# A change to a kernel

A Trainium2 kernel in raw Bass. Each change is traced through the code before it is run; then its result is given, and at the end why.

## The inputs

From the reference program:

~~~python
kernel_name = 'mk_gnn_preln_d4_gnn_r16_56ef97'
~~~

The reference program's inputs, by name, type and shape:

~~~text
x: float32 [3125, 128]
src: int32 [100000]
dst: int32 [100000]
edge_weight: float32 [100000]
L0_gnn_W_msg: float32 [2, 256, 256]
L0_gnn_b_msg: float32 [2, 256]
L0_gnn_W_ih: float32 [2, 384, 256]
L0_gnn_W_hh: float32 [2, 384, 128]
L0_gnn_b_ih: float32 [2, 384]
L0_gnn_b_hh: float32 [2, 384]
L1_gnn_W: float32 [128, 128]
L1_gnn_b: float32 [128]
L2_gnn_W_src: float32 [128, 128]
L2_gnn_b_src: float32 [128]
L2_gnn_W_dst: float32 [128, 128]
L2_gnn_b_dst: float32 [128]
L2_gnn_W_v: float32 [128, 128]
L2_gnn_b_v: float32 [128]
L3_gnn_W1: float32 [128, 128]
L3_gnn_b1: float32 [128]
L3_gnn_W_self: float32 [128, 128]
L3_gnn_W_neigh: float32 [128, 128]
L3_gnn_b_sage: float32 [128]
L3_gnn_W2: float32 [128, 128]
L3_gnn_b2: float32 [128]
~~~

## The kernel

This version passes the check below. Parts that the changes do not touch are left out, as marked.

~~~python
import concourse.bass as bass
from concourse import mybir
from contextlib import ExitStack
N = 3125
E = 100000
P = 128
F = 128
NBR = -(-N // P)
NB = 28
NG = NB // 4
TAIL = N - (NBR - 1) * P
TILE = 128
CT = 4
CE = CT * TILE
NC = 196
R = 4
IT = NC // R
EB = 7
TR = EB * P
# ... lines 20 to 24 left out
def build(nc, a, out):
# ... lines 26 to 28 left out
    with ctx:
        def sb(name, shape, dt=f32):
            return ctx.enter_context(nc.sbuf_tensor(name, shape, dt))
        def sem(name):
            return ctx.enter_context(nc.semaphore(name))
        def dram(name, shape, dt=f32):
            return nc.dram_tensor(name, shape, dt).ap()
        dst_rows = dram("dst_rows", (TR + 1, TILE), i32)
# ... lines 37 to 45 stand in the diff
        X = sb("X", [P, NB, F])
        AH = sb("AH", [P, NB, 2 * F])
        A = AH[:, :, 0:F]
        H = AH[:, :, F:2 * F]
        V = sb("V", [P, NB, F])
        HTx = sb("HTx", [P, NB * P + 1])
        HT = HTx[:, 0:NB * P]
        AT = V[:, :, :].rearrange("p b c -> p (b c)")
        VT = sb("VT", [P, NB * P])
# ... lines 55 to 61 stand in the diff
        ones = sb("ones", [P, P])
        dst_i, src_i, w_t, dst_f = (VT[:, k * TR:(k + 1) * TR].rearrange("p (b e) -> p b e", e=TILE) for k in range(4))
        dst_i, src_i = dst_i.bitcast(i32), src_i.bitcast(i32)
# ... lines 65 to 69 left out
        prev_f = sb("prev_f", [P, EB])
# ... lines 71 to 86 left out
        last_i = sb("last_i", [P, NB], i32)
        deg = sb("deg", [P, NB])
        has = sb("has", [P, NB])
# ... lines 90 to 93 left out
        mean = sb("mean", [P, NB])
        rstd = sb("rstd", [P, NB])
        tails = HTx[0:1, 0:2 * TR].rearrange("p (u t) -> p u t", u=2)
# ... lines 97 to 103 stand in the diff
        ST = sb("ST", [P, 2, CE])
        OSF = sb("OSF", [P, 2, CT, 2 * F])
        OS = OSF[:, :, :, 0:F]
        RB = sb("RB", [P, 2, CE + 1])
        D01 = sb("D01", [P, 2, 2 * CE])
        GZ = VT[:, 0:R * CE].rearrange("p (s k f) -> p s k f", s=R, f=F)
        HM = VT[:, R * CE:(R + 2) * CE].rearrange("p (s e) -> p s e", s=2)
        DN = HT[:, 0:2 * CE].rearrange("p (s e) -> p s e", s=2)
        sring = HT[:, 2 * CE:4 * CE].bitcast(bf16).rearrange("p (s e) -> p s e", s=R)
        M2 = sb("M2", [P, 2, 2, 512])
        Ee, NV = M2[:, 0, :, :], M2[:, 1, :, :]
        big = G[:, :, :, :].rearrange("p a b c -> p (a b c)")
        rgate = D01[:, 0, 0:512]
        omz = D01[:, 0, 512:1024]
        cand = D01[:, 1, 0:512]
        tnh = D01[:, 1, 512:1024]
        WN = big[:, 0:NWB * P].rearrange("p (b c) -> p b c", c=P)
        EV = big[:, 0:2 * 4 * 256].rearrange("p (s k c) -> p s k c", s=2, c=256)
        TF = M2[:, :, :, :].rearrange("p a b c -> p (a b c)")[:, 0:EB * F].rearrange("p (b f) -> p b f", f=F)
        P_t = V[:, 0:EB, :]
        lead = V[:, EB:2 * EB, :]
        fbc = V[:, 2 * EB:3 * EB, :]
        S_t = V[:, 3 * EB:4 * EB, :]
        rows_i = A.bitcast(i32)
        junk = H[:, 0:EB, :]
        head_t = H[:, EB:2 * EB, :]
        first_t = H[:, 3 * EB:4 * EB, :]
        src_f = H[:, 2 * EB:3 * EB, :]
        PS = ctx.enter_context(nc.psum_tensor("PS", [P, 8, 512], f32))
# ... lines 133 to 138 stand in the diff
        cst2 = sem("cst2")
        cst = sem("cst")
        pst = sem("pst")
# ... lines 142 to 147 left out
        lns = sem("lns")
        nstep = sem("nstep")
        tr = sem("tr")
# ... lines 151 to 157 stand in the diff
        mev = sem("mev")
        gr = sem("gr")
        gact = sem("gact")
        gdve = sem("gdve")
# ... lines 162 to 187 left out
        gld = [sem(f"gld{h}") for h in range(R)]
        gstaged = sem("gstaged")
# ... lines 190 to 204 stand in the diff
                with eng.Fori(1, IT) as i:
                    body(i, False)
# ... lines 207 to 210 left out
        def _(sp):
            for t in range(2):
                o = t * 13
# ... lines 214 to 222 stand in the diff
            for k, s in enumerate(("L1_gnn_W", "L3_gnn_W1", "L3_gnn_W_self", "L3_gnn_W_neigh", "L3_gnn_W2")):
                sp.dma_start(WD[:, k, :], a[s]).then_inc(ldw, 16)
            sp.dma_start(brow[0:1, B2:B2 + P], a["L3_gnn_b2"].rearrange("(o f) -> o f", o=1)).then_inc(ldw, 16)
            sp.dma_start(bcol[:, 0:1], a["L3_gnn_b1"].rearrange("(f o) -> f o", o=1)).then_inc(ldw, 16)
# ... lines 227 to 232 stand in the diff
                sp.dma_start(tile[0:FULL - nfull * P, nfull, :], a[name][nfull * P * TILE:FULL * TILE].rearrange("(p e) -> p e", e=TILE)).then_inc(ld, 16)
                sp.dma_start(tile[FULL - nfull * P:FULL - nfull * P + 1, nfull, 0:REST], a[name][FULL * TILE:E].rearrange("(o e) -> o e", o=1)).then_inc(ld, 16)
            sp.dma_start(X[:, 0:NBR - 1, :], a["x"][0:(NBR - 1) * P, :].rearrange("(j p) f -> p j f", p=P)).then_inc(ld, 16)
            sp.dma_start(X[0:TAIL, NBR - 1, :], a["x"][(NBR - 1) * P:N, :]).then_inc(ld, 16)
# ... lines 237 to 240 left out
            sp.dma_start(prev_i[:, :], dst_rows[0:TR, TILE - 1:TILE].rearrange("(b p) o -> p (b o)", p=P), allow_slow_non_contiguous=True).then_inc(prevld, 16)
# ... lines 242 to 248 left out
            def prefetch(h, chunk, mask):
                sp.dma_start(mring[:, h, :], mask[bass.ds(chunk * CE, CE)].partition_broadcast(P)).then_inc(mld[h], 16)
# ... lines 251 to 266 left out
            def att_pass():
# ... lines 268 to 271 left out
                def load(h, c):
                    at = bass.ds(c * CE, CE)
                    sp.dma_start(GZ[:, h, :, :], run_d[at, :].rearrange("(k e) f -> e k f", e=TILE)).then_inc(gld[h], 16)
                    sp.dma_start(mring[:, h, :], cut_d[at].partition_broadcast(P)).then_inc(gld[h], 16)
                    sp.dma_start(sring[:, h, :], seg_d[at].partition_broadcast(P)).then_inc(gld[h], 16)
                def store(q, c):
                    sp.wait_ge(ev, 3 * NC + c + 1)
                    sp.dma_start(frac_d[bass.ds(c * CE, CE), :].rearrange("(k e) f -> e k f", e=TILE), OSF[:, q, :, :]).then_inc(odma[q], 16)
                for h in range(R):
                    load(h, h)
                def body(i, first, last):
                    for h in range(R):
                        c = i * R + h
                        if not last:
# ... lines 286 to 291 left out
                    body(i, False, False)
                body(IT - 1, False, True)
# ... lines 294 to 308 stand in the diff
            nf = NC * CT // P
            for b in range(nf):
                sp.dma_start(at_tiles[b * P:(b + 1) * P, :], TF[:, b, :]).then_inc(zt, 16)
            sp.dma_start(at_tiles[nf * P:NC * CT, :], TF[0:NC * CT - nf * P, nf, :]).then_inc(zt, 16)
# ... lines 313 to 319 stand in the diff
            sp.wait_ge(osem, 1)
            sp.dma_start(out[0:(NBR - 1) * P, :].rearrange("(j p) f -> p j f", p=P), X[:, 0:NBR - 1, :]).then_inc(zsem, 16)
            sp.dma_start(out[(NBR - 1) * P:N, :], X[0:TAIL, NBR - 1, :]).then_inc(zsem, 16)
            sp.wait_ge(zsem, 32)
        @block.gpsimd
        def _(pool):
            pool.memset(ident[:, :], 0.0).then_inc(cst, 1)
            pool.memset(ones[:, :], 1.0).then_inc(cst, 1)
# ... lines 328 to 335 left out
            def rows_of(dest, table, idx, done):
                pool.indirect_dma_start(dest, None, table, bass.IndirectOffsetOnAxis(ap=idx, axis=0)).then_inc(done, 16)
# ... lines 338 to 345 left out
            def sum_pass(s, ntab):
                pool.wait_ge(tabst, ntab)
                def body(i, first):
                    for h in range(R):
                        pool.wait_ge(staged, s * (NC + R) + i * R + h + 1)
# ... lines 351 to 354 left out
            def att_pass():
                pool.wait_ge(mev, MEV_L2 + NG)
                for j in range(NBR):
                    pool.indirect_dma_start(run_d, bass.IndirectOffsetOnAxis(ap=head_i[:, j:j + 1], axis=0), V[:, j, :], None).then_inc(zsc, 16)
                pool.wait_ge(tabst, 64)
                for b in range(EB):
                    rows_of(TF[:, b, :], tab_d, tfirst_i[:, b:b + 1], tfg)
                for q in range(2):
                    pool.wait_ge(attst[q], 16 * ((NG + 1 - q) // 2))
                def body(i, first):
                    for h in range(R):
                        pool.wait_ge(gstaged, i * R + h + 1)
                        pool.sem_inc(turn, 1)
                        for k in range(CT):
                            rows_of(G[:, h, k, :], tab_sv, stage[:, h, k:k + 1], ggath[h])
                fori(pool, 1, body)
            def node_rows(p):
                for q in range(2):
# ... lines 373 to 381 stand in the diff
            node_rows(1)
            sum_pass(2, 48)
# ... lines 384 to 389 left out
        def _(pe):
            def turn4(bank, blocks):
                for k, b in enumerate(blocks):
# ... lines 393 to 414 stand in the diff
                b0 = 2 * (n % 2)
                for b in range(EB):
                    last = nc.tensor.transpose(PS[:, b0 + b // 4, (b % 4) * P:(b % 4 + 1) * P], tab[:, b, :], ident[:, :])
                last.then_inc(pst, 1)
            pe.wait_ge(setup, 6)
            for b in range(EB):
                last = nc.tensor.matmul(PS[:, 6 + b // 4, (b % 4) * P:(b % 4 + 1) * P], fbc[:, b, :], ident[:, :], start=True, stop=True)
            last.then_inc(pst, 1)
            pe.wait_ge(setup, 50)
            for u, t in enumerate((P_t, lead)):
                for b in range(EB):
                    last = nc.tensor.matmul(PS[0:1, 6 + b // 4, (b % 4) * P:(b % 4 + 1) * P] if u == 0 else PS[0:1, b // 4, (b % 4) * P:(b % 4 + 1) * P],
                                            t[:, b, P - 1:P], ident[:, :], start=True, stop=True)
            last.then_inc(pst, 1)
            pe.wait_ge(setup, 51)
            for b in range(EB):
                last = nc.tensor.matmul(PS[:, 6, b:b + 1], carry[0:1, b * P:(b + 1) * P], ones[0:1, 0:1], start=True, stop=True)
            last.then_inc(pst, 1)
            pe.wait_ge(setup, 101)
            pe.wait_ge(tre, 8)
            for j in range(NB):
                last = nc.tensor.matmul(PS[0:1, j // 4, (j % 4) * P:(j % 4 + 1) * P], cum[:, j:j + 1], ident[:, :], start=True, stop=True)
            last.then_inc(pst, 1)
            pe.wait_ge(setup, 103)
            for j in range(NB):
                last = nc.tensor.matmul(PS[:, 7, j:j + 1], degrow[0:1, j * P:(j + 1) * P], ones[0:1, 0:1], start=True, stop=True)
            last.then_inc(pst, 1)
            pe.wait_ge(segm, 1)
            for b in range(EB):
                last = nc.tensor.transpose(PS[:, b // 4, (b % 4) * P:(b % 4 + 1) * P], head_t[:, b, :], ident[:, :])
            last.then_inc(pst, 1)
            pe.wait_ge(setup, 104)
            def sum_pass(s, p, weighted):
                C = s * NC
                CA = p * NC
                def body(i, first):
                    for h in range(R):
# ... lines 452 to 458 left out
                        turn4(q, [G[:, h, k, 0:F] for k in range(CT)]).then_inc(xt, 1)
# ... lines 460 to 462 left out
                        turn4(2 + q, [ST[:, q, k * P:(k + 1) * P] for k in range(CT)]).then_inc(back, 1)
                fori(pe, s, body)
            def att_pass():
                pe.wait_ge(cst2, 2)
                def front(i, h, c, young):
# ... lines 468 to 472 left out
                    for k in range(CT):
                        o = PS[:, q, k * P:(k + 1) * P]
                        nc.tensor.matmul(o, G[:, h, k, 0:F], ident[:, :], start=True, stop=False)
                        last = nc.tensor.matmul(o, GZ[:, h, k, :], HM[:, q, k * P:(k + 1) * P], start=False, stop=True)
                    last.then_inc(ga, 1)
                def values(h, c, young):
# ... lines 479 to 481 left out
                    turn4(6 + q, [G[:, h, k, F:2 * F] for k in range(CT)]).then_inc(gv, 1)
                def turn_back(q, c, young):
                    pe.wait_ge(gback, GB * c + GB)
                    pe.wait_ge(ev, 3 * NC + c)
                    turn4(2, [ST[:, q, k * P:(k + 1) * P] for k in range(CT)])
                    turn4(3, [DN[:, q, k * P:(k + 1) * P] for k in range(CT)]).then_inc(back, 1)
# ... lines 488 to 508 left out
                turn_back((NC - 1) % 2, NC - 1, False)
            st = {"mm": 0, "gr": 0}
            for r in range(2):
                o = r * 13
                pe.wait_ge(h_ready, r + 1)
                turn_nodes(lambda b: H[:, b, :])
# ... lines 515 to 603 stand in the diff
            def take(dests):
                for d in dests:
                    n = state["tr"]
                    act.wait_ge(tr, n + 1)
# ... lines 608 to 616 stand in the diff
                act.wait_ge(lnv, n)
                nc.scalar.activation(rstd[:, 0:NBR], tmpn[:, 0:NBR], ACT.Sqrt).then_inc(lns, 1)
            def sum_pass(s, p, weighted):
                CA = p * NC
                def body(i, first):
                    for h in range(R):
                        c, q = i * R + h, h % 2
                        if weighted:
                            act.wait_ge(gath[h], 64 * (s * IT + i) + 64)
                            act.sem_inc(turn, 1)
                            for k in range(CT):
                                last = nc.scalar.activation(G[:, h, k, 0:F], G[:, h, k, 0:F], ACT.Copy, scale=w_e[:, bass.ds(c * CT + k, 1)])
                            last.then_inc(scaled, 1)
                        act.wait_ge(back, CA + c + 1)
                        if not (first and h < 2):
                            act.wait_ge(odma[q], 16 * (p * (NC // 2) + i * 2 + h // 2))
                        nc.scalar.activation(OS[:, q, :, :], PS[:, 2 + q, :].rearrange("p (k f) -> p k f", f=F), ACT.Copy).then_inc(ev, 1)
                fori(act, s, body)
            def att_pass():
                def fifth(q, c, young):
# ... lines 637 to 639 left out
                    nc.scalar.activation(Ee[:, q, :], PS[:, q, :], ACT.Copy, scale=0.2).then_inc(ge, 1)
                def take_out(q, c, k):
                    act.wait_ge(back, 3 * NC + c + 1)
                    act.wait_ge(odma[q], 16 * k)
                    for b, o in ((2, 0), (3, F)):
                        last = nc.scalar.activation(OSF[:, q, :, o:o + F], PS[:, b, :].rearrange("p (k f) -> p k f", f=F), ACT.Copy)
                    last.then_inc(ev, 1)
                def body(i, first, final):
                    for h in range(R):
# ... lines 649 to 656 left out
                        nc.scalar.activation(D01[:, q, CE:2 * CE], D01[:, q, CE:2 * CE], ACT.Exp).then_inc(gx, 1)
                        if not (first and h < 1):
                            take_out(1 - q, c - 1, 3 * (NC // 2) + i * 2 + (h + 1) // 2 - 1)
# ... lines 660 to 664 left out
                take_out((NC - 1) % 2, NC - 1, 4 * (NC // 2) - 1)
            ln_sqrt(1)
            for r in range(2):
# ... lines 668 to 693 stand in the diff
            assert state["mm"] == MEV_L1
            sum_pass(2, 2, True)
            ln_sqrt(3)
            take(groups(HT))
            for g in range(NG):
# ... lines 699 to 724 stand in the diff
            chain = {"n": 0}
            def step(ins):
                chain["n"] += 1
                ins.then_inc(nstep, 1)
                dve.wait_ge(nstep, chain["n"])
            v = nc.vector
            v.memset(dst_i[:, :, :], NONE)
            v.memset(src_i[:, :, :], 0)
# ... lines 733 to 738 stand in the diff
            step(v.memset(ST[:, :, :], 0.0))
            step(v.memset(RB[:, :, :], 0.0))
            dve.wait_ge(cleared, 4)
# ... lines 742 to 748 stand in the diff
            pv = PS[:, :, :].rearrange("p b c -> p (b c)")
            v.tensor_copy(src_e[:, :], pv[:, 0:TR]).then_inc(setup, 3)
            step(v.tensor_copy(identb[:, :], ident[:, :]))
            dve.wait_ge(prevld, 16)
            step(v.tensor_copy(prev_f[:, :], prev_i[:, :]))
            v.tensor_tensor(keep_t[:, :, 1:TILE], dst_f[:, :, 1:TILE], dst_f[:, :, 0:TILE - 1], ALU.is_equal)
            step(v.tensor_tensor(keep_t[:, :, 0], dst_f[:, :, 0], prev_f[:, :], ALU.is_equal))
            v.tensor_scalar(cut_t[:, :, :], keep_t[:, :, :], BIG, -BIG, ALU.mult, ALU.add).then_inc(setup, 1)
            v.tensor_copy(fbc, dst_f[:, :, 0:1].to_broadcast([P, EB, P])).then_inc(setup, 1)
            step(v.tensor_copy(nval[:, :], nval_i[:, :]))
            step(v.tensor_scalar(src_f, keep_t[:, :, :], -1.0, 1.0, ALU.mult, ALU.add))
# ... lines 760 to 765 left out
            v.tensor_scalar(head_t, head_t, -1.0, None, ALU.add).then_inc(segm, 1)
# ... lines 767 to 773 left out
            for b in range(EB):
                v.tensor_tensor_scan(P_t[:, b, :], keep_t[:, b, :], w_t[:, b, :], 0.0, ALU.mult, ALU.add)
                last = v.tensor_tensor_scan(lead[:, b, :], keep_t[:, b, :], zero[:, :], 1.0, ALU.mult, ALU.add)
            last.then_inc(setup, 43)
# ... lines 778 to 780 left out
            v.tensor_tensor_scan(carry[:, 1:TR + 1], tails[:, 1, :], tails[:, 0, :], 0.0, ALU.mult, ALU.add).then_inc(setup, 1)
            dve.wait_ge(pst, 5)
            step(v.tensor_copy(cprev[:, :], PS[:, 6, 0:EB]))
            for b in range(EB):
                last = v.scalar_tensor_tensor(S_t[:, b, :], lead[:, b, :], cprev[:, b:b + 1], P_t[:, b, :], ALU.mult, ALU.add)
            last.then_inc(setup, 49)
# ... lines 787 to 790 left out
            v.tensor_tensor(cum[:, :], trow[:, :], cnt2[:, :], ALU.add).then_inc(setup, 1)
            dve.wait_ge(setup, 101)
            step(v.tensor_scalar(trow[:, :], cum[:, :], -1.0, 0.0, ALU.add, ALU.max))
            v.tensor_copy(last_i[:, :], trow[:, :]).then_inc(setup, 1)
# ... lines 795 to 797 left out
            v.tensor_tensor(degrow[:, :], row[:, 1:NB * P + 1], row[:, 0:NB * P], ALU.subtract).then_inc(setup, 1)
            dve.wait_ge(pst, 7)
            v.tensor_copy(deg[:, :], PS[:, 7, 0:NB]).then_inc(setup, 1)
            dve.wait_ge(setup, 104)
            step(v.tensor_scalar(has[:, :], deg[:, :], 1.0, None, ALU.min))
            step(v.tensor_tensor(cum[:, :], cum[:, :], deg[:, :], ALU.subtract))
            step(v.tensor_scalar(trow[:, :], nval[:, :], float(NC * CE), None, ALU.add))
            step(v.tensor_tensor(cum[:, :], cum[:, :], trow[:, :], ALU.subtract))
            step(v.tensor_tensor(cum[:, :], cum[:, :], has[:, :], ALU.mult))
            step(v.tensor_tensor(cum[:, :], cum[:, :], trow[:, :], ALU.add))
# ... lines 808 to 814 stand in the diff
            dve.wait_ge(wg, 16 * NB)
            step(v.tensor_tensor(wlast[:, :], wlast[:, :], has[:, :], ALU.mult))
            step(v.tensor_scalar(wlast[:, :], wlast[:, :], 1.0, None, ALU.add))
            step(v.tensor_scalar(tmpn[:, :], wlast[:, :], 1e-30, None, ALU.max))
            v.reciprocal(tmpn[:, :], tmpn[:, :]).then_inc(setup, 1)
            step(v.tensor_scalar(wlast[:, :], wlast[:, :], 0.0, None, ALU.is_gt))
            dve.wait_ge(sq, 1)
# ... lines 822 to 829 stand in the diff
                step(v.tensor_scalar(mean[:, 0:NBR], mean[:, 0:NBR], 1.0 / F, None, ALU.mult))
                step(v.tensor_tensor(c, x, bc(mean), ALU.subtract))
                step(v.tensor_tensor(h, c, c, ALU.mult))
                step(v.tensor_reduce(tmpn[:, 0:NBR], h, AX.X, ALU.add))
                v.tensor_scalar(tmpn[:, 0:NBR], tmpn[:, 0:NBR], 1.0 / F, EPS, ALU.mult, ALU.add).then_inc(lnv, 1)
                dve.wait_ge(lns, n)
                step(v.reciprocal(rstd[:, 0:NBR], rstd[:, 0:NBR]))
                v.scalar_tensor_tensor(h, c, 0.0, bc(rstd), ALU.max, ALU.mult).then_inc(h_ready, 1)
            def stage_ahead(h, tile, done):
                v.tensor_scalar(stage[:, h, :], src_e[:, bass.ds(tile, CT)], 0.0, None, ALU.add).then_inc(done, 1)
            def sum_pass(s, p):
                C = s * NC
                if s:
                    dve.wait_ge(staged, s * (NC + R))
                for h in range(R):
                    stage_ahead(h, h * CT, staged)
                def body(i, first):
                    for h in range(R):
# ... lines 848 to 850 left out
                        if not (first and h < 2):
                            dve.wait_ge(back, p * NC + c - 1)
                        if not (first and h < 1):
                            dve.wait_ge(scan, C + c)
                        v.tensor_tensor_scan(ST[:, q, :], mring[:, h, :], PS[:, q, :], ST[:, 1 - q, CE - 1:CE], ALU.mult, ALU.add).then_inc(scan, 1)
                        stage_ahead(h, (c + R) * CT, staged)
                fori(dve, s, body)
            def att_pass():
                dve.wait_ge(staged, 3 * (NC + R))
                dve.wait_ge(tre, TRE_L2)
                dve.wait_ge(mm, MEV_L2 + NG)
# ... lines 862 to 871 left out
                def part_a(i, h, c, young, chunk0, final):
# ... lines 873 to 875 left out
                    v.tensor_copy(RB[:, q, 0:1], RB[:, 1 - q, CE:CE + 1]).then_inc(gfront, 1)
                    dve.wait_ge(gfront, GF * c + 2)
                    v.tensor_tensor_scan(RB[:, q, 1:CE + 1], mring[:, h, :], Ee[:, q, :], RB[:, q, 0:1], ALU.add, ALU.max).then_inc(gfront, 1)
# ... lines 879 to 883 left out
                    v.tensor_tensor(D01[:, q, CE:2 * CE], Ee[:, q, :], RB[:, q, 1:CE + 1], ALU.subtract).then_inc(gfront, 1)
                def part_b(h, c, young, chunk0, final):
# ... lines 886 to 890 left out
                    v.tensor_tensor(NV[:, q, :], D01[:, q, CE:2 * CE], PS[:, 6 + q, :], ALU.mult).then_inc(gback, 1)
                    if not young:
                        dve.wait_ge(back, 3 * NC + c - 1)
                    if not chunk0:
                        dve.wait_ge(gback, GB * c)
                    v.tensor_tensor_scan(DN[:, q, :], D01[:, q, 0:CE], D01[:, q, CE:2 * CE], DN[:, 1 - q, CE - 1:CE], ALU.mult, ALU.add).then_inc(gback, 1)
                    dve.wait_ge(gback, GB * c + 1)
                    v.tensor_tensor_scan(ST[:, q, :], D01[:, q, 0:CE], NV[:, q, :], ST[:, 1 - q, CE - 1:CE], ALU.mult, ALU.add).then_inc(gback, 1)
# ... lines 899 to 910 left out
                part_b((NC - 1) % R, NC - 1, False, False, True)
            layernorm(1)
            st = {"gr": 0}
            for r in range(2):
                dve.wait_ge(h_ready, r + 1)
                if r == 0:
                    dve.wait_ge(maskst, 48)
# ... lines 918 to 943 stand in the diff
                if r == 0:
                    dve.sem_inc(h_ready, 1)
            step(v.tensor_tensor(X[:, 0:NBR, :], X[:, 0:NBR, :], H[:, 0:NBR, :], ALU.add))
# ... lines 947 to 953 stand in the diff
            step(v.tensor_tensor(A[:, r_, :], A[:, r_, :], V[:, r_, :], ALU.add))
            step(v.tensor_tensor(A[:, r_, :], A[:, r_, :], bc(dis), ALU.mult))
            step(v.tensor_tensor(A[:, r_, :], A[:, r_, :], b1bc[:, :].unsqueeze(1).to_broadcast([P, NBR, F]), ALU.add))
            step(v.tensor_tensor(X[:, r_, :], X[:, r_, :], A[:, r_, :], ALU.add))
# ... lines 958 to 964 stand in the diff
            step(v.tensor_tensor(X[:, r_, :], X[:, r_, :], A[:, r_, :], ALU.add))
# ... lines 966 to 977 stand in the diff
_INS = ["x", "src", "dst", "edge_weight", "L0_gnn_W_msg", "L0_gnn_b_msg", "L0_gnn_W_ih", "L0_gnn_W_hh",
        "L0_gnn_b_ih", "L0_gnn_b_hh", "L1_gnn_W", "L1_gnn_b", "L2_gnn_W_src", "L2_gnn_b_src", "L2_gnn_W_dst",
# ... lines 980 to 995 left out
~~~

## The check

Each version is built for the chip and then run in the instruction-level simulator with its race detector on. The run must end, and the outputs must be finite and agree with the reference within bounds. A version can fail by a data race, a semaphore race, a deadlock, NaN or inf, wrong values, a read of memory that it has not written, or a refusal by the build. The simulator fills memory that was never written with NaN and refuses most reads of bytes that still belong to an earlier tile.

## Change 1, to the kernel above

~~~diff
--- before.py
+++ after.py
@@ -37,9 +37,9 @@
         keep_d = dram("keep_d", (TR * TILE,), bf16)
         cut_d = dram("cut_d", (TR * TILE,), bf16)
         wsum_d = dram("wsum_d", (TR * TILE, 1))
-        tabs = [dram(f"tab{p}", (NB * P, F)) for p in range(4)]
-        tab_sv = dram("tab_sv", (NB * P, 2 * F))
-        tab_d = dram("tab_d", (NB * P, F))
+        tabs = [dram(f"tab{p}", (NBR * P, F)) for p in range(4)]
+        tab_sv = dram("tab_sv", (NBR * P, 2 * F))
+        tab_d = dram("tab_d", (NBR * P, F))
         seg_d = dram("seg_d", (TR * TILE,), bf16)
         run_d = dram("run_d", (NC * CE + NB * P, F))
         frac_d = dram("frac_d", (NC * CE, 2 * F))
@@ -55,7 +55,10 @@
         NWB = 29
         WT = sb("WT", [P, NWB, P])
         WD = sb("WD", [P, 5, P])
-        brow = sb("brow", [1, 2 * 1024 + 512])
+        brow = sb("brow", [1, 512])
+        bmcol = sb("bmcol", [P, 2, 2])
+        US = sb("US", [P, 2, 2, 3 * P])
+        bgate = sb("bgate", [3, 2, 512])
         bcol = sb("bcol", [P, 2])
         b1bc = sb("b1bc", [P, F])
         ident = sb("ident", [P, P])
@@ -97,7 +100,8 @@
         carry = HTx[0:1, 2 * TR:3 * TR + 1]
         cprev = sb("cprev", [P, EB])
         row = HTx[0:1, :]
-        degrow = sb("degrow", [1, NB * P])
+        bmul = sb("bmul", [3, NB * P])
+        degrow = bmul[0:1, :]
         stage = sb("stage", [P, R, CT], i32)
         G = sb("G", [P, R, CT, 2 * F])
         mring = sb("mring", [P, R, CE], bf16)
@@ -133,6 +137,9 @@
         cleared = sem("cleared")
         ld = sem("ld")
         ldw = sem("ldw")
+        ldb = sem("ldb")
+        pwt = sem("pwt")
+        cg = sem("cg")
         dpad = sem("dpad")
         prevld = sem("prevld")
         setup = sem("setup")
@@ -151,7 +158,7 @@
         tre = sem("tre")
         v_ready = sem("v_ready")
         a_ready = sem("a_ready")
-        agg = sem("agg")
+        agg = [sem(f"agg{g}") for g in range(NG)]
         tabst = sem("tabst")
         attst = [sem(f"attst{q}") for q in range(2)]
         mm = sem("mm")
@@ -190,15 +197,9 @@
         ggath = [sem(f"ggath{h}") for h in range(R)]
         block = ctx.enter_context(nc.Block())
         SUM = [0, 1, 2, 4]
-        def blocks_of(t):
-            b = [("L0_gnn_W_msg", t, q, m) for q in range(2) for m in range(2)]
-            b += [("L0_gnn_W_ih", t, q, m) for q in range(3) for m in range(2)]
-            return b + [("L0_gnn_W_hh", t, q, 0) for q in range(3)]
-        def BM(t): return t * 1024
-        def BI(t): return t * 1024 + 256
-        def BH(t): return t * 1024 + 640
-        BQ = 2048
-        B2 = 2048 + 384
+        BQ, B2 = 0, 384
+        def KB(g):
+            return min(4, NBR - 4 * g)
         def fori(eng, p, body):
             if p == 0:
                 body(0, True)
@@ -214,9 +215,7 @@
                 sp.dma_start(WN[:, o:o + 4, :], a["L0_gnn_W_msg"][t].rearrange("(q p) (m c) -> p q m c", p=P, c=P)).then_inc(ldw, 16)
                 sp.dma_start(WN[:, o + 4:o + 10, :], a["L0_gnn_W_ih"][t].rearrange("(q p) (m c) -> p q m c", p=P, c=P)).then_inc(ldw, 16)
                 sp.dma_start(WN[:, o + 10:o + 13, :], a["L0_gnn_W_hh"][t].rearrange("(q p) c -> p q c", p=P)).then_inc(ldw, 16)
-                sp.dma_start(brow[0:1, BM(t):BM(t) + 256], a["L0_gnn_b_msg"][t:t + 1, :]).then_inc(ldw, 16)
-                sp.dma_start(brow[0:1, BI(t):BI(t) + 384], a["L0_gnn_b_ih"][t:t + 1, :]).then_inc(ldw, 16)
-                sp.dma_start(brow[0:1, BH(t):BH(t) + 384], a["L0_gnn_b_hh"][t:t + 1, :]).then_inc(ldw, 16)
+                sp.dma_start(bmcol[:, t, :], a["L0_gnn_b_msg"][t].rearrange("(q p) -> p q", p=P), allow_slow_non_contiguous=True).then_inc(ldw, 16)
             for k, s in enumerate(("src", "v", "dst")):
                 sp.dma_start(WN[:, 26 + k, :], a[f"L2_gnn_W_{s}"]).then_inc(ldw, 16)
                 sp.dma_start(brow[0:1, BQ + k * P:BQ + k * P + P], a[f"L2_gnn_b_{s}"].rearrange("(o f) -> o f", o=1)).then_inc(ldw, 16)
@@ -227,6 +226,10 @@
             sp.dma_start(bcol[:, 1:2], a["L3_gnn_b_sage"].rearrange("(f o) -> f o", o=1)).then_inc(ldw, 16)
             sp.dma_start(b1bc[:, :], a["L1_gnn_b"].partition_broadcast(P)).then_inc(ldw, 16)
             sp.wait_ge(cleared, 4)
+            for t in range(2):
+                sp.dma_start(bgate[1:2, t, 0:384], a["L0_gnn_b_ih"][t:t + 1, :]).then_inc(ldb, 16)
+                sp.dma_start(bgate[2:3, t, 0:256], a["L0_gnn_b_hh"][t:t + 1, 0:256]).then_inc(ldb, 16)
+                sp.dma_start(bgate[2:3, t, 384:512], a["L0_gnn_b_hh"][t:t + 1, 256:384]).then_inc(ldb, 16)
             for tile, name in ((dst_i, "dst"), (src_i, "src"), (w_t, "edge_weight")):
                 nfull = FULL // P
                 sp.dma_start(tile[:, 0:nfull, :], a[name][0:nfull * P * TILE].rearrange("(b p e) -> p b e", p=P, e=TILE)).then_inc(ld, 16)
@@ -294,15 +297,15 @@
                 store((NC - 1) % 2, NC - 1)
             for r in range(2):
                 sp.wait_ge(h_ready, r + 1)
-                sp.dma_start(tabs[r].rearrange("(j p) f -> p j f", p=P), H[:, :, :]).then_inc(tabst, 16)
+                sp.dma_start(tabs[r][0:NBR * P, :].rearrange("(j p) f -> p j f", p=P), H[:, 0:NBR, :]).then_inc(tabst, 16)
                 edge_pass(r, keep_d, lambda c: sp.wait_ge(ev, r * NC + c + 1), lambda c: sp.wait_ge(scan, r * NC + c + 1))
             sp.wait_ge(mev, MEV_L1)
-            sp.dma_start(tabs[2].rearrange("(j p) f -> p j f", p=P), V[:, :, :]).then_inc(tabst, 16)
+            sp.dma_start(tabs[2][0:NBR * P, :].rearrange("(j p) f -> p j f", p=P), V[:, 0:NBR, :]).then_inc(tabst, 16)
             edge_pass(2, keep_d, lambda c: sp.wait_ge(ev, 2 * NC + c + 1), lambda c: sp.wait_ge(scan, 2 * NC + c + 1))
             for g in range(NG):
                 sp.wait_ge(mev, MEV_L2 + g + 1)
-                sp.dma_start(tab_sv[g * 512:(g + 1) * 512, :].rearrange("(k p) f -> p k f", p=P), EV[:, g % 2, :, :]).then_inc(attst[g % 2], 16)
-            sp.dma_start(tab_d.rearrange("(j p) f -> p j f", p=P), V[:, :, :]).then_inc(tabst, 16)
+                sp.dma_start(tab_sv[g * 512:g * 512 + KB(g) * P, :].rearrange("(k p) f -> p k f", p=P), EV[:, g % 2, 0:KB(g), :]).then_inc(attst[g % 2], 16)
+            sp.dma_start(tab_d[0:NBR * P, :].rearrange("(j p) f -> p j f", p=P), V[:, 0:NBR, :]).then_inc(tabst, 16)
             sp.wait_ge(zsc, 16 * NBR)
             sp.wait_ge(tfg, 16 * EB)
             at_tiles = run_d[0:NC * CE, :].rearrange("(t e) f -> t (e f)", e=TILE)[:, 0:F]
@@ -313,7 +316,7 @@
             sp.wait_ge(zt, 16 * (nf + 1))
             att_pass()
             sp.wait_ge(tre, TRE_H1N)
-            sp.dma_start(tabs[3].rearrange("(j p) f -> p j f", p=P), V[:, :, :]).then_inc(tabst, 16)
+            sp.dma_start(tabs[3][0:NBR * P, :].rearrange("(j p) f -> p j f", p=P), V[:, 0:NBR, :]).then_inc(tabst, 16)
             edge_pass(3, keep_d, lambda c: sp.wait_ge(ev, 4 * NC + c + 1), lambda c: sp.wait_ge(scan, 3 * NC + c + 1))
             for h in range(R):
                 sp.wait_ge(mld[h], 16 * 200)
@@ -373,9 +376,9 @@
                     pool.wait_ge(odma[q], 16 * (NC // 2) * (p + 1))
                 for j in range(NBR):
                     if p == 3:
-                        rows_of(AH[:, j, :], frac_d, last_i[:, j:j + 1], agg)
+                        rows_of(AH[:, j, :], frac_d, last_i[:, j:j + 1], agg[j // 4])
                     else:
-                        rows_of(A[:, j, :], run_d[0:NC * CE, :], last_i[:, j:j + 1], agg)
+                        rows_of(A[:, j, :], run_d[0:NC * CE, :], last_i[:, j:j + 1], agg[j // 4])
             sum_pass(0, 16)
             node_rows(0)
             sum_pass(1, 32)
@@ -393,22 +396,33 @@
                     last = nc.tensor.transpose(PS[:, bank, k * P:(k + 1) * P], b, ident[:, :])
                 return last
             state = {"tr": 0}
-            def turn_nodes(src, first_of=lambda g: None):
+            def turn_nodes(src):
                 for g in range(NG):
-                    first_of(g)
-                    n = state["tr"]
-                    if n >= 2:
-                        pe.wait_ge(tre, n - 1)
-                    turn4(4 + n % 2, [src(4 * g + k) for k in range(4)]).then_inc(tr, 1)
-                    state["tr"] += 1
+                    turn_group(src, g)
+            def turn_group(src, g):
+                n = state["tr"]
+                if n >= 2:
+                    pe.wait_ge(tre, n - 1)
+                turn4(4 + n % 2, [src(4 * g + k) for k in range(KB(g))]).then_inc(tr, 1)
+                state["tr"] += 1
             pe.wait_ge(cst, 4)
-            pe.wait_ge(ldw, 16 * 27)
+            pe.wait_ge(ldw, 16 * 23)
             for g in range(8):
                 n = state["tr"]
                 if n >= 2:
                     pe.wait_ge(tre, n - 1)
                 turn4(4 + n % 2, [WN[:, b, :] for b in range(4 * g, min(4 * g + 4, NWB))]).then_inc(tr, 1)
                 state["tr"] += 1
+            pe.wait_ge(tre, state["tr"])
+            for t in range(2):
+                ih = WT[:, t * 13 + 4:t * 13 + 10, :].rearrange("p (q m) c -> p q m c", m=2)
+                for half in range(2):
+                    for m in range(2):
+                        last = nc.tensor.matmul(PS[:, 2 * half + t, 0:384], WN[:, t * 13 + 2 * m + half, :], ih[:, :, m, :], start=m == 0, stop=m == 1)
+                for m in range(2):
+                    last = nc.tensor.matmul(PS[0:1, 4 + t, 0:384], bmcol[:, t, m:m + 1], ih[:, :, m, :], start=m == 0, stop=m == 1)
+            last.then_inc(pwt, 1)
+            pe.wait_ge(cg, 1)
             for n, (tab, need) in enumerate(((src_f, 1), (w_t, 1))):
                 pe.wait_ge(setup, need)
                 pe.wait_ge(ld, 16 * 11)
@@ -515,89 +529,74 @@
                 pe.wait_ge(v_ready, r + 1)
                 turn_nodes(lambda b: V[:, b, :])
                 sum_pass(r, r, False)
-                pe.wait_ge(a_ready, r + 1)
-                turn_nodes(lambda b: A[:, b, :])
-                pe.wait_ge(tre, state["tr"])
+                hh = WT[:, o + 10:o + 13, :]
                 for g in range(NG):
-                    n = slice(g * 512, (g + 1) * 512)
-                    if st["mm"]:
-                        pe.wait_ge(mev, st["mm"])
-                    for m in range(2):
-                        nc.tensor.matmul(PS[:, 6 + m, :], WT[:, o + 2 * m, :], AT[:, n], start=True, stop=False)
-                        nc.tensor.matmul(PS[:, 6 + m, :], WT[:, o + 2 * m + 1, :], VT[:, n], start=False, stop=False)
-                        last = nc.tensor.matmul(PS[:, 6 + m, :], brow[0:1, BM(r) + m * P:BM(r) + (m + 1) * P], degrow[0:1, n], start=False, stop=True)
-                    last.then_inc(mm, 1)
-                    st["mm"] += 1
-                    pe.wait_ge(mev, st["mm"])
+                    pe.wait_ge(agg[g], 16 * KB(g) * (r + 1))
+                    turn_group(lambda b: A[:, b, :], g)
+                    pe.wait_ge(tre, state["tr"])
                     if st["gr"]:
                         pe.wait_ge(gdve, 2 * st["gr"] - 1)
-                    ih = WT[:, o + 4:o + 10, :].rearrange("p (q m) c -> p q m c", m=2)
-                    hh = WT[:, o + 10:o + 13, :]
-                    for k in range(4):
-                        on = ones[0:1, :]
-                        hb = HT[:, g * 512 + k * P:g * 512 + (k + 1) * P]
-                        m0, m1 = (M2[:, g % 2, m, k * P:(k + 1) * P] for m in range(2))
-                        rz, inn, hn = PS[:, k, 0:256], PS[:, k, 256:384], PS[:, k, 384:512]
-                        nc.tensor.matmul(rz, m0, ih[:, 0:2, 0, :], start=True, stop=False)
-                        nc.tensor.matmul(rz, m1, ih[:, 0:2, 1, :], start=False, stop=False)
-                        nc.tensor.matmul(rz, hb, hh[:, 0:2, :], start=False, stop=False)
-                        nc.tensor.matmul(rz, on, brow[0:1, BI(r):BI(r) + 256], start=False, stop=False)
-                        nc.tensor.matmul(rz, on, brow[0:1, BH(r):BH(r) + 256], start=False, stop=True)
-                        nc.tensor.matmul(inn, m0, ih[:, 2, 0, :], start=True, stop=False)
-                        nc.tensor.matmul(inn, m1, ih[:, 2, 1, :], start=False, stop=False)
-                        nc.tensor.matmul(inn, on, brow[0:1, BI(r) + 256:BI(r) + 384], start=False, stop=True)
-                        nc.tensor.matmul(hn, hb, hh[:, 2, :], start=True, stop=False)
-                        last = nc.tensor.matmul(hn, on, brow[0:1, BH(r) + 256:BH(r) + 384], start=False, stop=True)
+                    for k in range(KB(g)):
+                        n = slice(g * 512 + k * P, g * 512 + (k + 1) * P)
+                        nc.tensor.matmul(PS[:, k, :], bmul[:, n], bgate[:, r, :], start=True, stop=False)
+                        nc.tensor.matmul(PS[:, k, 0:256], HT[:, n], hh[:, 0:2, :], start=False, stop=False)
+                        nc.tensor.matmul(PS[:, k, 384:512], HT[:, n], hh[:, 2, :], start=False, stop=False)
+                        nc.tensor.matmul(PS[:, k, 0:384], VT[:, n], US[:, r, 1, :], start=False, stop=False)
+                        last = nc.tensor.matmul(PS[:, k, 0:384], AT[:, n], US[:, r, 0, :], start=False, stop=True)
                     last.then_inc(gr, 1)
                     st["gr"] += 1
             pe.wait_ge(h_ready, 3)
             turn_nodes(lambda b: H[:, b, :])
             pe.wait_ge(tre, state["tr"])
-            def product(groups, banks, lag):
+            def product(groups, alternate=True):
                 for g in range(NG):
-                    if st["mm"]:
-                        pe.wait_ge(mev, st["mm"] - lag)
+                    if g == 0 or not alternate:
+                        if st["mm"]:
+                            pe.wait_ge(mev, st["mm"])
+                    elif g >= 2:
+                        pe.wait_ge(mev, st["mm"] - 1)
                     groups(g).then_inc(mm, 1)
                     st["mm"] += 1
             def xw(g):
-                for k in range(4):
+                for k in range(KB(g)):
                     last = nc.tensor.matmul(PS[:, 6 + g % 2, k * P:(k + 1) * P], HT[:, g * 512 + k * P:g * 512 + (k + 1) * P], WD[:, 0, :], start=True, stop=True)
                 return last
-            product(xw, None, 0)
+            product(xw)
             sum_pass(2, 2, True)
             pe.wait_ge(h_ready, 4)
             turn_nodes(lambda b: H[:, b, :])
             pe.wait_ge(tre, state["tr"])
             def qkv(g):
-                for k in range(4):
+                for k in range(KB(g)):
                     nc.tensor.matmul(PS[:, k, 0:384], HT[:, g * 512 + k * P:g * 512 + (k + 1) * P], WT[:, 26:29, :], start=True, stop=False)
                     last = nc.tensor.matmul(PS[:, k, 0:384], ones[0:1, :], brow[0:1, BQ:BQ + 384], start=False, stop=True)
                 return last
-            product(qkv, None, 0)
+            product(qkv, False)
             pe.wait_ge(mev, st["mm"])
             att_pass()
             pe.wait_ge(h_ready, 5)
             turn_nodes(lambda b: H[:, b, :])
             pe.wait_ge(tre, state["tr"])
-            product(lambda g: nc.tensor.matmul(PS[:, 6 + g % 2, :], WD[:, 1, :], HT[:, g * 512:(g + 1) * 512], start=True, stop=True), None, 0)
+            product(lambda g: nc.tensor.matmul(PS[:, 6 + g % 2, 0:KB(g) * P], WD[:, 1, :], HT[:, g * 512:g * 512 + KB(g) * P], start=True, stop=True))
             pe.wait_ge(mev, st["mm"])
             turn_nodes(lambda b: VT[:, b * P:(b + 1) * P])
             assert state["tr"] == TRE_H1N
             sum_pass(3, 4, False)
-            pe.wait_ge(a_ready, 3)
+            pe.wait_ge(a_ready, 1)
             turn_nodes(lambda b: A[:, b, :])
             pe.wait_ge(tre, state["tr"])
             def hidden(g):
-                nc.tensor.matmul(PS[:, 6 + g % 2, :], WD[:, 2, :], VT[:, g * 512:(g + 1) * 512], start=True, stop=False)
-                return nc.tensor.matmul(PS[:, 6 + g % 2, :], WD[:, 3, :], AT[:, g * 512:(g + 1) * 512], start=False, stop=True)
-            product(hidden, None, 0)
+                n = slice(g * 512, g * 512 + KB(g) * P)
+                nc.tensor.matmul(PS[:, 6 + g % 2, 0:KB(g) * P], WD[:, 2, :], VT[:, n], start=True, stop=False)
+                return nc.tensor.matmul(PS[:, 6 + g % 2, 0:KB(g) * P], WD[:, 3, :], AT[:, n], start=False, stop=True)
+            product(hidden)
             pe.wait_ge(mev, st["mm"])
             def last_product(g):
-                for k in range(4):
+                for k in range(KB(g)):
                     nc.tensor.matmul(PS[:, 6 + g % 2, k * P:(k + 1) * P], HT[:, g * 512 + k * P:g * 512 + (k + 1) * P], WD[:, 4, :], start=True, stop=False)
                     last = nc.tensor.matmul(PS[:, 6 + g % 2, k * P:(k + 1) * P], ones[0:1, :], brow[0:1, B2:B2 + P], start=False, stop=True)
                 return last
-            product(last_product, None, 0)
+            product(last_product)
         @block.scalar
         def _(act):
             state = {"tr": 0, "mm": 0, "gr": 0}
@@ -608,9 +607,16 @@
                     nc.scalar.activation(d, PS[:, 4 + n % 2, 0:d.free_size()], ACT.Copy).then_inc(tre, 1)
                     state["tr"] += 1
             def groups(t):
-                return [t[:, g * 512:(g + 1) * 512] for g in range(NG)]
+                return [t[:, g * 512:g * 512 + KB(g) * P] for g in range(NG)]
             wt = WT[:, :, :].rearrange("p b c -> p (b c)")
             take([wt[:, g * 512:min((g + 1) * 512, NWB * P)] for g in range(8)])
+            act.wait_ge(pwt, 1)
+            act.wait_ge(cleared, 4)
+            for t in range(2):
+                for half in range(2):
+                    nc.scalar.activation(US[:, t, half, :], PS[:, 2 * half + t, 0:384], ACT.Copy)
+                last = nc.scalar.activation(bgate[0:1, t, 0:384], PS[0:1, 4 + t, 0:384], ACT.Copy)
+            last.then_inc(cg, 1)
             act.wait_ge(setup, 105)
             nc.scalar.activation(dis[:, :], tmpn[:, :], ACT.Sqrt).then_inc(sq, 1)
             def ln_sqrt(n):
@@ -668,26 +674,22 @@
                 take(groups(HT))
                 take(groups(VT))
                 sum_pass(r, r, False)
-                take(groups(AT))
                 for g in range(NG):
-                    act.wait_ge(mm, state["mm"] + 1)
-                    if state["gr"] >= 2:
-                        act.wait_ge(gr, state["gr"] - 1)
-                    nc.scalar.activation(M2[:, g % 2, :, :], PS[:, 6:8, :], ACT.Copy).then_inc(mev, 1)
-                    state["mm"] += 1
+                    take([groups(AT)[g]])
                     state["gr"] += 1
                     act.wait_ge(gr, state["gr"])
                     if state["gr"] > 1:
                         act.wait_ge(gdve, 2 * (state["gr"] - 1))
-                    nc.scalar.activation(rgate.rearrange("p (k c) -> p k c", c=P), PS[:, 0:4, 0:128], ACT.Sigmoid)
-                    nc.scalar.activation(omz.rearrange("p (k c) -> p k c", c=P), PS[:, 0:4, 128:256], ACT.Sigmoid, scale=-1.0).then_inc(gact, 1)
+                    n = slice(0, KB(g))
+                    nc.scalar.activation(rgate.rearrange("p (k c) -> p k c", c=P)[:, n, :], PS[:, n, 0:128], ACT.Sigmoid)
+                    nc.scalar.activation(omz.rearrange("p (k c) -> p k c", c=P)[:, n, :], PS[:, n, 128:256], ACT.Sigmoid, scale=-1.0).then_inc(gact, 1)
                     act.wait_ge(gdve, 2 * state["gr"] - 1)
-                    nc.scalar.activation(tnh, cand, ACT.Tanh).then_inc(gact, 1)
+                    nc.scalar.activation(tnh[:, 0:KB(g) * P], cand[:, 0:KB(g) * P], ACT.Tanh).then_inc(gact, 1)
             ln_sqrt(2)
             take(groups(HT))
             for g in range(NG):
                 act.wait_ge(mm, state["mm"] + 1)
-                for k in range(4):
+                for k in range(KB(g)):
                     last = nc.scalar.activation(V[:, 4 * g + k, :], PS[:, 6 + g % 2, k * P:(k + 1) * P], ACT.Copy, scale=dis[:, 4 * g + k:4 * g + k + 1])
                 last.then_inc(mev, 1)
                 state["mm"] += 1
@@ -699,26 +701,27 @@
                 act.wait_ge(mm, state["mm"] + 1)
                 if g >= 2:
                     act.wait_ge(attst[g % 2], 16 * (g // 2))
-                nc.scalar.activation(EV[:, g % 2, :, :], PS[:, 0:4, 0:256], ACT.Copy)
-                nc.scalar.activation(V[:, 4 * g:4 * g + 4, :], PS[:, 0:4, 256:384], ACT.Copy).then_inc(mev, 1)
+                n = KB(g)
+                nc.scalar.activation(EV[:, g % 2, 0:n, :], PS[:, 0:n, 0:256], ACT.Copy)
+                nc.scalar.activation(V[:, 4 * g:4 * g + n, :], PS[:, 0:n, 256:384], ACT.Copy).then_inc(mev, 1)
                 state["mm"] += 1
             att_pass()
             ln_sqrt(4)
             take(groups(HT))
             for g in range(NG):
                 act.wait_ge(mm, state["mm"] + 1)
-                nc.scalar.activation(VT[:, g * 512:(g + 1) * 512], PS[:, 6 + g % 2, :], ACT.Relu, bias=bcol[:, 0:1]).then_inc(mev, 1)
+                nc.scalar.activation(groups(VT)[g], PS[:, 6 + g % 2, 0:KB(g) * P], ACT.Relu, bias=bcol[:, 0:1]).then_inc(mev, 1)
                 state["mm"] += 1
-            take([V[:, 4 * g:4 * g + 4, :] for g in range(NG)])
+            take([V[:, 4 * g:4 * g + KB(g), :] for g in range(NG)])
             sum_pass(3, 4, False)
             take(groups(AT))
             for g in range(NG):
                 act.wait_ge(mm, state["mm"] + 1)
-                nc.scalar.activation(HT[:, g * 512:(g + 1) * 512], PS[:, 6 + g % 2, :], ACT.Relu, bias=bcol[:, 1:2]).then_inc(mev, 1)
+                nc.scalar.activation(groups(HT)[g], PS[:, 6 + g % 2, 0:KB(g) * P], ACT.Relu, bias=bcol[:, 1:2]).then_inc(mev, 1)
                 state["mm"] += 1
             for g in range(NG):
                 act.wait_ge(mm, state["mm"] + 1)
-                nc.scalar.activation(H[:, 4 * g:4 * g + 4, :], PS[:, 6 + g % 2, :].rearrange("p (k c) -> p k c", c=P), ACT.Relu).then_inc(mev, 1)
+                nc.scalar.activation(H[:, 4 * g:4 * g + KB(g), :], PS[:, 6 + g % 2, 0:KB(g) * P].rearrange("p (k c) -> p k c", c=P), ACT.Relu).then_inc(mev, 1)
                 state["mm"] += 1
         @block.vector
         def _(dve):
@@ -733,6 +736,8 @@
             v.memset(noprev[:, :], -1)
             v.memset(w_t[:, :, :], 0.0).then_inc(cleared, 2)
             step(v.memset(onesb[:, :], 1.0))
+            step(v.memset(bmul[:, :], 1.0))
+            step(v.memset(bgate[:, :, :], 0.0))
             v.memset(X[:, NBR - 1:NB, :], 0.0).then_inc(cleared, 2)
             step(v.memset(carry[:, 0:1], 0.0))
             step(v.memset(zero[:, :], 0.0))
@@ -742,7 +747,7 @@
             dve.wait_ge(ld, 16 * 11)
             v.tensor_copy(src_f, src_i[:, :, :]).then_inc(setup, 1)
             step(v.tensor_copy(dst_f[:, :, :], dst_i[:, :, :]))
-            step(v.tensor_scalar(prev_f[:, :], dst_f[:, :, 0], float(NB * P - 1), None, ALU.min))
+            step(v.tensor_scalar(prev_f[:, :], dst_f[:, :, 0], float(NBR * P - 1), None, ALU.min))
             step(v.tensor_copy(tfirst_i[:, :], prev_f[:, :]))
             dve.wait_ge(cst, 4)
             dve.wait_ge(pst, 1)
@@ -808,7 +813,6 @@
             step(v.tensor_copy(head_i[:, :], cum[:, :]))
             dve.wait_ge(pst, 8)
             step(v.tensor_copy(head_e[:, :], pv[:, 0:TR]))
-            step(v.memset(H[:, NBR:NB, :], 0.0))
             step(v.tensor_scalar(invdeg[:, :], deg[:, :], 1.0, None, ALU.max))
             step(v.reciprocal(invdeg[:, :], invdeg[:, :]))
             step(v.tensor_tensor(invdeg[:, :], invdeg[:, :], has[:, :], ALU.mult))
@@ -822,8 +826,9 @@
             step(v.tensor_tensor(dis[:, :], dis[:, :], wlast[:, :], ALU.mult))
             def bc(t):
                 return t[:, 0:NBR].unsqueeze(2).to_broadcast([P, NBR, F])
-            def bcn(t):
-                return t[:, :].unsqueeze(2).to_broadcast([P, NB, F])
+            def gathered(p):
+                for g in range(NG):
+                    dve.wait_ge(agg[g], 16 * KB(g) * p)
             def layernorm(n):
                 x, c, h = X[:, 0:NBR, :], A[:, 0:NBR, :], H[:, 0:NBR, :]
                 step(v.tensor_reduce(mean[:, 0:NBR], x, AX.X, ALU.add))
@@ -918,26 +923,22 @@
                     dve.wait_ge(wg, 16 * NB)
                 else:
                     dve.wait_ge(tre, 8 + 3 * NG)
-                v.tensor_tensor(V[:, :, :], H[:, :, :], bcn(deg), ALU.mult).then_inc(v_ready, 1)
-                if r == 0:
-                    step(v.memset(A[:, NBR:NB, :], 0.0))
+                v.tensor_tensor(V[:, 0:NBR, :], H[:, 0:NBR, :], bc(deg), ALU.mult).then_inc(v_ready, 1)
                 sum_pass(r, r)
-                dve.wait_ge(agg, 16 * NBR * (r + 1))
-                v.tensor_tensor(A[:, 0:NBR, :], A[:, 0:NBR, :], bc(has), ALU.mult).then_inc(a_ready, 1)
                 dve.wait_ge(tabst, 16 * (r + 1))
                 for g in range(NG):
                     n = st["gr"]
-                    kk = slice(4 * g, 4 * g + 4)
+                    kk = slice(4 * g, 4 * g + KB(g))
                     dve.wait_ge(gact, 2 * n + 1)
-                    cd = cand.rearrange("p (k c) -> p k c", c=P)
-                    tn = tnh.rearrange("p (k c) -> p k c", c=P)
-                    oz = omz.rearrange("p (k c) -> p k c", c=P)
-                    step(v.tensor_tensor(cd, rgate.rearrange("p (k c) -> p k c", c=P), PS[:, 0:4, 384:512], ALU.mult))
-                    v.tensor_tensor(cd, cd, PS[:, 0:4, 256:384], ALU.add).then_inc(gdve, 1)
+                    cd = cand.rearrange("p (k c) -> p k c", c=P)[:, 0:KB(g), :]
+                    tn = tnh.rearrange("p (k c) -> p k c", c=P)[:, 0:KB(g), :]
+                    oz = omz.rearrange("p (k c) -> p k c", c=P)[:, 0:KB(g), :]
+                    step(v.tensor_tensor(cd, rgate.rearrange("p (k c) -> p k c", c=P)[:, 0:KB(g), :], PS[:, 0:KB(g), 384:512], ALU.mult))
+                    v.tensor_tensor(cd, cd, PS[:, 0:KB(g), 256:384], ALU.add).then_inc(gdve, 1)
                     dve.wait_ge(gact, 2 * n + 2)
                     step(v.tensor_tensor(tn, tn, H[:, kk, :], ALU.subtract))
                     step(v.tensor_tensor(tn, tn, oz, ALU.mult))
-                    step(v.tensor_tensor(tn, tn, has[:, kk].unsqueeze(2).to_broadcast([P, 4, F]), ALU.mult))
+                    step(v.tensor_tensor(tn, tn, has[:, kk].unsqueeze(2).to_broadcast([P, KB(g), F]), ALU.mult))
                     v.tensor_tensor(H[:, kk, :], H[:, kk, :], tn, ALU.add).then_inc(gdve, 1)
                     st["gr"] += 1
                 dve.wait_ge(gdve, 2 * st["gr"])
@@ -947,7 +948,7 @@
             layernorm(2)
             dve.wait_ge(h_ready, 3)
             sum_pass(2, 2)
-            dve.wait_ge(agg, 16 * NBR * 3)
+            gathered(3)
             dve.wait_ge(tabst, 48)
             r_ = slice(0, NBR)
             step(v.tensor_tensor(A[:, r_, :], A[:, r_, :], bc(has), ALU.mult))
@@ -958,7 +959,7 @@
             layernorm(3)
             dve.wait_ge(h_ready, 4)
             att_pass()
-            dve.wait_ge(agg, 16 * NBR * 4)
+            gathered(4)
             step(v.reciprocal(H[:, r_, :], H[:, r_, :]))
             step(v.tensor_tensor(A[:, r_, :], A[:, r_, :], H[:, r_, :], ALU.mult))
             step(v.tensor_tensor(A[:, r_, :], A[:, r_, :], bc(has), ALU.mult))
@@ -966,12 +967,12 @@
             layernorm(4)
             dve.wait_ge(h_ready, 5)
             sum_pass(3, 4)
-            dve.wait_ge(agg, 16 * NBR * 5)
+            gathered(5)
             v.tensor_tensor(A[:, r_, :], A[:, r_, :], bc(invdeg), ALU.mult).then_inc(a_ready, 1)
             dve.wait_ge(mev, MEV_L1 + 4 * NG)
             v.tensor_tensor(X[:, r_, :], X[:, r_, :], H[:, r_, :], ALU.add).then_inc(osem, 1)
-MEV_L1 = 3 * NG
-MEV_L2 = 3 * NG
+MEV_L1 = NG
+MEV_L2 = NG
 TRE_H1N = 8 + 10 * NG
 TRE_L2 = 8 + 8 * NG
 GF, GB = 4, 3
~~~

### Trace

1. The diff, in order.
 - DRAM tables `tabs`, `tab_sv` and `tab_d` shrink from 28 to 25 blocks.
 - `brow` shrinks to 512 words; `bmcol`, `US`, `bgate` are new.
 - `degrow` becomes row 0 of the new `bmul`.
 - Semaphores `ldb`, `pwt`, `cg` are new, and `agg` becomes seven semaphores.
 - The bias offset helpers go and `KB(g)` arrives.
 - SP loads `bmcol` (on `ldw`) and six slices of `bgate` (on `ldb`). Its table stores shrink.
 - Pool gathers count on `agg[j // 4]`.
 - PE gains `turn_group`, a weight product in banks 0-5, and a GRU with five matmuls per block; `product` is reworked.
 - ACT copies `US` and `bgate` row 0 and loses the `M2` evacuation.
 - DVE gains two memsets, loses pad memsets and the GRU `has` multiply, and uses `KB` slices.
 - `MEV_L1` and `MEV_L2` become `NG`.

2. Shapes. NBR = 25 and NG = 7, so `KB` is 4 for g = 0..5 and 1 for g = 6, a sum of 25. Can a gather index leave the 3200-row tables? `prev_f` is clamped to `float(NBR * P - 1)` = 3199 before `tfirst_i`. `src_i` is padded with 0 and real nodes are below 3125. The table stores cover 25 blocks, and those of `tab_sv` end at 3072 + 128 = 3200. In bounds.

3. `ldw` count. Per t there are three weight loads and one `bmcol`: 8 in all. The L2 loop gives 6, `WD` 5, and b2, b1, b_sage and `b1bc` 4. The total is 23, as `pe.wait_ge(ldw, 16 * 23)` states.

4. Weight product. `WN` block 2m + half holds message-output rows of half m and input half `half`. As the stationary operand it gives inputs by outputs when multiplied by `ih[:, :, m, :]`, summed over m. `US[:, r, 0, :]` then meets `AT` and `US[:, r, 1, :]` meets `VT`, matching the removed code's pairing. `bmcol[:, t, m:m + 1]` gives a 1 by 384 row. Each accumulation group has its own bank among 0-3 and 4-5, so no `start=True` clears another's bits.

5. Does PE write banks 4 and 5 while ACT still reads them? `pe.wait_ge(tre, state["tr"])` with 8 closes that. ACT reads banks 0-5 after `pwt` 1, and PE reuses them only after `pe.wait_ge(cg, 1)`. ACT waits `cleared` 4, which DVE reaches without PE, so no cycle arises.

6. `bgate` layout. Row 0 has message bias through W_ih in 0:384, row 1 b_ih in 0:384, row 2 b_hh in 0:256 and 384:512; the rest is the memset's zero. `bmul` is 1.0 with row 0 overwritten by degrees. The K = 3 matmul with `start=True` covers the whole bank, and later matmuls add to columns 0:256, 384:512 and 0:384. Values and legality hold.

7. Who writes `bgate` before the GRU reads it? The memset is a `step`, complete before the second `cleared` increment, so DMAs and ACT come after it. ACT's row 0 write ends in `cg`, which PE awaits. The other writes are
 `sp.dma_start(bgate[1:2, t, 0:384], ...).then_inc(ldb, 16)` and the two `bgate[2:3, ...]` loads. Two trips raise `ldb` to 96.
 Is there a wait on `ldb`? The diff names `ldb` at its declaration and at these three increments only. Left-out lines are unchanged, and `ldb` did not exist there, so they hold no wait on it.

8. Does another wait cover those loads? PE waits `ld` for 16 * 11, raised by later DMAs of the same SP queue. The Trainium skill's DMA page states that completion is not FIFO per issuing engine: a later DMA's full count says nothing of an earlier one's landing. `cg` counts ACT's work, and ACT writes row 0 only. `agg[g]`, `tre` and `gdve` trace back to gathers, ACT and DVE, none of which waits on those six loads. The first read, `nc.tensor.matmul(PS[:, k, :], bmul[:, n], bgate[:, r, :], start=True, stop=False)` at r = 0, g = 0, k = 0, is therefore unordered with six DMA writes. In time the loads will have landed long before, so values would be right; the ordering is absent on every schedule.

9. Aggregation counts. At r = 0, `agg[0]` needs 64 and `agg[6]` 16; at r = 1, 128 and 32. `gathered(3)`, `(4)` and `(5)` ask 16 * KB(g) * p, matching node_rows 2, p == 3 and the last. All increments of one pass precede the next by long chains.

10. Does the lost `has` multiply matter? A node without edges gathers some finite run row; its update is multiplied by `has` in the `tn` step, so H is kept. Later layers keep their multiplies.

11. Banks 0-3 on entering the GRU: PE waits `agg[g]`, reached after `odma`, after ACT's `ev`, after each scan. For later groups, PE waits `gdve` 2n - 1, which follows DVE's PSUM reads, and DVE followed ACT's gates. Closed.

12. Counters. `mev` now counts xw 7, qkv 14, W1 21, hidden 28, last 35; `MEV_L1 + 4 * NG` = 35. `tre` keeps three turns per round, so `TRE_L2` and `TRE_H1N` remain right. `a_ready` is raised once and waited for 1. `product` with alternate banks waits one group behind from g = 2: at g = 2 it needs the evacuation of group 0, the bank it reuses.

13. Space grows by 516 words per partition, about 2 KiB, with left-out allocations; no total can be formed.

14. Weighing: everything traced closes except `bgate` rows 1 and 2. They are written by DMA on `ldb`, which nothing awaits, and read by PE. The forecast is a data race between those loads and the first GRU matmul; a pass would need the detector to order DMAs of one queue.

Verdict before the run: it fails with a data race (chance of passing: 10 in 100).

### Result

The version failed with a semaphore race.

~~~text
SemaphoreRace: The program ends on core 0 but no engine of the core is ordered after these semaphore increments. Wait for each on core 0 before the program ends (a plain Pool drain also waits for Pool's own DMAs):
  semaphore $103 ldb: SP (I-76) (incremented it to 16), SP (I-77) (incremented it to 32), SP (I-78) (incremented it to 48), 2 more, and last SP (I-81) (incremented it to 96)
~~~

## Trying a fix

Step 7 found that nothing awaits `ldb`, and step 8 that no other wait covers its loads. The message's SP increments, I-76 to I-81, reaching 96, are the six `bgate` loads. PE reads their rows, so PE needs the wait before its GRU matmuls.

~~~diff
--- before.py
+++ after.py
@@ -424,4 +424,5 @@
             last.then_inc(pwt, 1)
             pe.wait_ge(cg, 1)
+            pe.wait_ge(ldb, 16 * 6)
             for n, (tab, need) in enumerate(((src_f, 1), (w_t, 1))):
                 pe.wait_ge(setup, need)
~~~

Two trips of three loads give 6 * 16 = 96, so the wait passes only when every load has landed, and PE's later `bgate` reads and the program's end are ordered after it. No cycle appears: SP needs only `cleared` 4, which DVE raises without PE. No memory is added. The remaining risk is a second fault among the split `agg` counts or the shortened `product` waits, though those traced closed. Chance of passing: 91 in 100.

The patched version passed the check.

The run confirms that the wait on `ldb` ends the semaphore race with nothing hidden behind it; the patched version was not run on a chip. It cures the missing wait, and PE waits for the later `ld` loads soon after it anyway. A wait just before the first GRU matmul would also do. One claim in the cause is false, "no other wait covers its loads": `pe.wait_ge(ld, 16 * 11)` does, as explained below.

## Why change 1 failed

The rule comes from the message: at program end some engine of the core must be ordered after each semaphore increment of a DMA such as these. Before the change the gate biases went into `brow` on `ldw`, and `pe.wait_ge(ldw, 16 * 27)` counted them. The change moved them to a semaphore of their own without a wait.

A chip would likely not be harmed (not run). PE already waits `pe.wait_ge(ld, 16 * 11)`, the total of the eleven later loads on the same queue. Among them is `X[:, 0:NBR - 1, :]`, a 128-partition transfer. By the Trainium skill's DMA page such a tile runs on 16 engines, descriptors are consumed in ring order, and each engine's semaphore write lands only after that engine's earlier writes. The `bgate` bytes have therefore landed once `ld` reaches 176.

The trace in hindsight. Step 7 found the cause. Step 8 then went wrong. It took the page's "not FIFO per issuing engine" to mean that a later DMA's full count never says anything about an earlier one. The page's example is a later transfer on one engine that follows one on 16.

Here the order is the other way round: small `bgate` loads come first, then a 128-partition load whose 16 strongly ordered increments cover every engine. The claim in step 8 that the ordering is "absent on every schedule" is therefore false by that page, and so is the data race named in step 14. The first try took the claim over from step 8, though its patch did not depend on it.

What was left was a semaphore fault, visible from the six increments and the lack of any wait on `ldb`. That the `ld` wait is why no data race was reported is likely; the message does not say.

To carry over. When a change adds a semaphore that DMAs raise, check that some engine is ordered after every increment before the program ends. One wait for the full count serves for all the increments that it counts, and by the message a plain Pool drain serves for Pool's own DMAs. Before calling its data raced, check whether a wait for the full count of a later 16-engine DMA of the same queue already covers the bytes.
